# A change to a kernel

A Trainium2 kernel in raw Bass. Each change is traced through the code before it is run; then its result is given, and at the end why.

## The inputs

From the reference program:

~~~python
kernel_name = 'mk_conv_preact_d4_conv_nchw256_r2_007c32'
~~~

The reference program's inputs, by name, type and shape:

~~~text
x: float32 [2, 128, 48, 48]
L0_conv_pw_w: float32 [128, 128]
L0_conv_off_w: float32 [18, 128]
L0_conv_off_b: float32 [18]
L0_conv_dw_w: float32 [128, 3, 3]
L1_conv_w1: float32 [32, 128]
L1_conv_b1: float32 [32]
L1_conv_gamma: float32 [32]
L1_conv_beta: float32 [32]
L1_conv_w2: float32 [6272, 32]
L1_conv_b2: float32 [6272]
L2_conv_w_om: float32 [27, 128, 3, 3]
L2_conv_b_om: float32 [27]
L2_conv_w_dc: float32 [128, 128, 3, 3]
L2_conv_b_dc: float32 [128]
L3_conv_Wq: float32 [128, 128]
L3_conv_Wk: float32 [128, 128]
L3_conv_Wv: float32 [128, 128]
L3_conv_Wo: float32 [128, 128]
~~~

## The kernel

This version passes the check below. Parts that the changes do not touch are left out, as marked.

~~~python
from contextlib import ExitStack
import numpy as np
import concourse.bass as bass
from concourse import mybir
F32 = mybir.dt.float32
BF16 = mybir.dt.bfloat16
I32 = mybir.dt.int32
ALU = mybir.AluOpType
ACT = mybir.ActivationFunctionType
AX = mybir.AxisListType
B, C, H, W = 2, 128, 48, 48
S = H * W
N = B * S
GROUP = 4
ROWS = 8
CH = ROWS * W
NCH = S // CH
BANK = 512
K2 = 9
PW = 50
QT = 20
QN = QT * 128
GUARD = 64
TROWS = QN + GUARD
CORNERS = (0, 1, PW, PW + 1)
TILES = S // 128
SLOTS = 2
K7 = 7
TAPS = K7 * K7
RED = 32
IW = W + K7 - 1
IN = IW * IW
RP = 3 * RED
WQ = 4
HEADS, HD = 8, 16
NH = B * HEADS
KT = S // 128
# ... lines 38 to 49 stand in the diff
    def link(self, ins):
        self.count += 1
        ins.then_inc(self.sem, 1)
        self.eng.wait_ge(self.sem, self.base + self.count)
def semaphores(ctx, nc, prefix, names):
    return {n: ctx.enter_context(nc.semaphore(f"{prefix}_{n}")) for n in names.split()}
GN_SEMS = "stats means var std norm gchain gst "
def norm_vector(nc, dve, s, t, write):
    chain = Chain(dve, s["gchain"])
    for b in range(B):
        for q in range(NCH):
            last = nc.vector.bn_stats(t["bst"][:, b, q, :], t["x"][:, b * S + q * CH:b * S + (q + 1) * CH])
    chain.link(last)
    for b in range(B):
        last = nc.vector.bn_aggr(t["mv"][:, b, :], t["bst"][:, b, :, :].rearrange("p q e -> p (q e)"))
    chain.link(last)
    chain.link(nc.vector.tensor_tensor(t["msq"][:, :], t["mv"][:, :, 0], t["mv"][:, :, 0], ALU.mult))
    nc.vector.tensor_tensor(t["mv"][:, :, 1], t["mv"][:, :, 1], t["msq"][:, :], ALU.add).then_inc(s["stats"], 1)
    dve.wait_ge(s["means"], 1)
    chain.link(nc.vector.tensor_copy(t["gm"][:, :, :].rearrange("p b e -> p (b e)"), t["ps"][:, 0, 0:2 * B]))
    chain.link(nc.vector.tensor_tensor(t["msq"][:, :], t["gm"][:, :, 0], t["gm"][:, :, 0], ALU.mult))
    nc.vector.tensor_tensor(t["var"][:, :], t["gm"][:, :, 1], t["msq"][:, :], ALU.subtract).then_inc(s["var"], 1)
    dve.wait_ge(s["std"], 1)
    chain.link(nc.vector.reciprocal(t["rstd"][:, :], t["std"][:, :]))
# ... lines 74 to 77 left out
    nc.tensor.matmul(t["ps"][:, 0, 0:2 * B], t["gavg"][:, :], t["mv"][:, :, :].rearrange("p b e -> p (b e)"),
                     start=True, stop=True).then_inc(s["means"], 1)
# ... lines 80 to 82 left out
def window(img, b, r, ky, kx):
    at = (ROWS * r + ky) * PW + kx
    return img[:, b, at:at + ROWS * PW].rearrange("p (r w) -> p r w", w=PW)[:, :, 0:W]
SAMPLE_SEMS = GN_SEMS + ("zeroed pw_mm image off_mm offs tok_mm tok ot_mm mask chain index table0 table1 "
                         "gap gaps copied gather0 gather1 first_corner summed turned_mm turned out_mm added diag passed")
def sampling_layer(nc, g, modulated):
    R = 27 if modulated else 18
    with ExitStack() as ctx:
        def sb(name, shape, dt=F32):
            return ctx.enter_context(nc.sbuf_tensor(f"l{2 * modulated}_{name}", shape, dt))
        s = semaphores(ctx, nc, f"l{2 * modulated}", SAMPLE_SEMS)
        t = g
        ps = g["ps"]
# ... lines 96 to 122 left out
        with nc.Block() as block:
            @block.gpsimd
            def _(pool):
                nc.gpsimd.memset(gap[:, :], 0.0).then_inc(s["gap"], 1)
                nc.gpsimd.memset(img[:, :, :], 0.0).then_inc(s["zeroed"], 1)
                def tile(b, i, slot):
# ... lines 129 to 133 left out
                    pool.sem_inc(s["passed"], 1)
# ... lines 135 to 139 left out
                for b in range(B):
                    pool.wait_ge(filled[b], 16 * len(CORNERS))
                    pool.wait_ge(s["index"], b + 1)
# ... lines 143 to 146 left out
            def _(sp):
                sp.wait_ge(s["gap"], 1)
                for b in range(B):
                    sp.dma_start(table[b][0:GUARD, :], gap[:, :]).then_inc(s["gaps"], 16)
                    sp.dma_start(table[b][QN:TROWS, :], gap[:, :]).then_inc(s["gaps"], 16)
                sp.wait_ge(s["gaps"], 16 * 2 * B)
                for b in range(B):
                    sp.wait_ge(s["tok"], (b + 1) * QT // 4)
# ... lines 155 to 159 left out
                for b in range(B):
                    sp.wait_ge(filled[b], 16 * len(CORNERS))
            @block.scalar
            def _(act):
                norm_scalar(nc, act, s, t)
                act.wait_ge(s["zeroed"], 1)
                for b in range(B):
# ... lines 167 to 183 left out
                    if modulated:
                        act.wait_ge(s["ot_mm"], b + 1)
# ... lines 186 to 189 left out
                act.sem_inc(s["turned"], SLOTS)
                with act.Fori(0, B * TILES // 2) as turn:
                    for slot in range(SLOTS):
                        i = turn * SLOTS + slot
                        act.wait_ge(gather[slot], turn * (16 * K2) + 16 * K2)
# ... lines 195 to 206 left out
            def _(dve):
# ... lines 208 to 221 left out
                        last = nc.vector.tensor_scalar(wk[:, k, :], g["ident"][:, :], g["dw"][:, k:k + 1], None,
                                                       ALU.mult)
                    last.then_inc(s["diag"], 1)
                chain = Chain(dve, s["chain"])
                for b in range(B):
                    dve.wait_ge(s["ot_mm"], b + 1)
# ... lines 228 to 252 left out
                    last.then_inc(s["index"], 1)
                    dve.wait_ge(s["index"], b + 1)
                dve.sem_inc(s["summed"], 3 * SLOTS)
                dve.sem_inc(s["added"], SLOTS)
                with dve.Fori(0, B * TILES // 2) as turn:
# ... lines 258 to 269 left out
                    for slot in range(SLOTS):
# ... lines 271 to 273 left out
                        if modulated:
                            ins = nc.vector.scalar_tensor_tensor(xt, ps[:, 6 + slot, 0:128], g["b_dc"][:, 0:1], xt,
                                                                 ALU.add, ALU.add)
                        else:
                            ins = nc.vector.tensor_tensor(xt, ps[:, 6 + slot, 0:128], xt, ALU.add)
                        ins.then_inc(s["added"], 1)
            @block.tensor
            def _(pe):
                norm_tensor(nc, pe, s, t)
                for b in range(B):
# ... lines 284 to 305 left out
                    for q in range(QT // 4):
# ... lines 307 to 309 left out
                        for j in range(4):
                            at = (4 * q + j) * 128
# ... lines 312 to 315 left out
                    for i in range(TILES):
                        at = b * S + i * 128
                        last = nc.tensor.transpose(ps[:, 6 + b, i * R:(i + 1) * R], offc[:, at:at + 128],
                                                   g["ident"][0:R, 0:R])
                    last.then_inc(s["ot_mm"], 1)
                pe.wait_ge(s["tok"], B * QT // 4)
                pe.wait_ge(s["index"], B)
                if not modulated:
                    pe.wait_ge(s["diag"], 1)
                pe.sem_inc(s["turned_mm"], SLOTS)
                pe.sem_inc(s["out_mm"], SLOTS)
# ... lines 327 to 344 left out
def involution_layer(nc, g):
    with ExitStack() as ctx:
        def sb(name, shape, dt=F32):
            return ctx.enter_context(nc.sbuf_tensor(f"l1_{name}", shape, dt))
        s = semaphores(ctx, nc, "l1", INV_SEMS)
        ps = g["ps"]
# ... lines 351 to 361 left out
        rest = sb("rest", [RP, 2, CH])
# ... lines 363 to 367 left out
        PAIRS = B * NCH // 2
        TP, RW = 2 * TAPS, 2 * K7
        with nc.Block() as block:
            @block.gpsimd
            def _(pool):
                nc.gpsimd.memset(pad[:, :, :], 0.0).then_inc(s["zeroed"], 1)
                with pool.Fori(0, PAIRS) as pair:
                    for row in range(RW):
# ... lines 376 to 384 left out
                        pool.wait_ge(s["psum"], pair * (4 * RW) + (4 * row + 2))
                        add(0, 2)
                        pool.wait_ge(s["dsum"], pair * RW + (row + 1))
                        add(4, 6)
            @block.scalar
            def _(act):
# ... lines 391 to 404 left out
                for n in range(B * NCH + 1):
                    if n < B * NCH:
                        src = red[:, n * CH:(n + 1) * CH]
                        if n >= 2:
                            act.wait_ge(s["rest"], n - 1)
# ... lines 410 to 413 left out
                    if n:
                        m = n - 1
                        act.wait_ge(s["rest"], m + 1)
# ... lines 417 to 420 left out
            def _(dve):
# ... lines 422 to 437 left out
                nc.vector.tensor_tensor(shift[:, :], g["beta"][:, :], shift[:, :], ALU.subtract).then_inc(s["rnorm"], 1)
                for n in range(B * NCH + 1):
                    if n < B * NCH:
                        at = slice(n * CH, (n + 1) * CH)
# ... lines 442 to 446 left out
                        nc.vector.tensor_tensor(rest[:, n % 2, :], relu[:, n % 2, :], first[:, n % 2, :],
                                                ALU.subtract).then_inc(s["rest"], 1)
                    if n:
                        m = n - 1
                        at = slice(m * CH, (m + 1) * CH)
                        dve.wait_ge(s["second"], m + 1)
                        nc.vector.tensor_tensor(mov_b[2 * RED:RP, at], rest[2 * RED:RP, m % 2, :],
                                                mov_a[2 * RED:RP, at], ALU.subtract).then_inc(s["prepared"], 1)
                dve.wait_ge(s["padded"], B)
                dve.sem_inc(s["products"], RING)
                dve.sem_inc(s["added"], 1)
# ... lines 458 to 461 left out
                def rows(pair, b, r2, first):
                    for row in range(RW):
                        half, ky = divmod(row, K7)
                        dve.wait_ge(s["acc_mm"], pair * RW + (row + 1))
                        for kx in range(K7):
                            dve.wait_ge(s["wgt_mm"], pair * TP + (row * K7 + kx + 1))
                            src = flat[:, bass.ds(b * IN + r2 * (2 * ROWS * IW) + (half * ROWS + ky) * IW,
                                                  ROWS * IW)] \
                                .rearrange("p (r w) -> p r w", w=IW)[:, :, kx:kx + W]
                            nc.vector.tensor_tensor(
                                prod[:, row % 2, kx, :].rearrange("p (r w) -> p r w", w=W),
                                ps[:, kx, 0:CH].rearrange("p (r w) -> p r w", w=W), src, ALU.mult) \
                                .then_inc(s["products"], 1)
                        dve.wait_ge(s["products"], pair * TP + (row * K7 + K7 - 1 + RING))
                        nc.vector.tensor_tensor(prod[:, row % 2, 4, :], prod[:, row % 2, 4, :],
                                                prod[:, row % 2, 5, :], ALU.add).then_inc(s["dsum"], 1)
                        if row == 1 and not first:
                            dve.wait_ge(s["acc_mm"], pair * RW + 2)
                            into_x(pair * 2 - 1)
                        if row == K7 + 1:
                            dve.wait_ge(s["acc_mm"], pair * RW + (K7 + 2))
                            into_x(pair * 2)
# ... lines 484 to 488 left out
                dve.wait_ge(s["acc_mm"], PAIRS * RW + 2)
                into_x(B * NCH - 1)
            @block.tensor
            def _(pe):
# ... lines 493 to 502 left out
                pe.sem_inc(s["acc_mm"], 2)
                def weights(pair, row, kx):
                    tap, k = row * K7 + kx, row * K7 % TAPS + kx
                    at = bass.ds(pair * (2 * CH) + (row // K7) * CH, CH)
                    pe.wait_ge(s["products"], pair * TP + (tap + 1))
                    nc.tensor.matmul(ps[:, kx, 0:CH], g["wgt_a"][:, k * 128:(k + 1) * 128], mov_a[:, at],
                                     start=True, stop=False)
                    nc.tensor.matmul(ps[:, kx, 0:CH], g["wgt_b"][:, k * 128:(k + 1) * 128], mov_b[:, at],
                                     start=False, stop=True).then_inc(s["wgt_mm"], 1)
                def add(pair, row):
                    pe.wait_ge(s["psum"], pair * (4 * RW) + (4 * row + 4))
                    if row % K7 == 0:
                        pe.wait_ge(s["added"], pair * 2 + (row // K7 + 1))
                    for j in (0, 4):
                        last = nc.tensor.matmul(ps[:, ACC, 0:CH], g["ident"][:, :], prod[:, row % 2, j, :],
                                                start=(row % K7 == 0 and j == 0),
                                                stop=(row % K7 == K7 - 1 and j == 4))
                    last.then_inc(s["acc_mm"], 1)
                def rows(pair, first):
                    for row in range(RW):
                        for kx in range(K7):
                            weights(pair, row, kx)
                            if kx == 1 and not (first and row < 2):
                                add(pair, row - 2)
                rows(0, True)
                with pe.Fori(1, PAIRS) as pair:
# ... lines 529 to 537 stand in the diff
            return ctx.enter_context(nc.sbuf_tensor(f"l3_{name}", shape, dt))
        s = semaphores(ctx, nc, "l3", ATT_SEMS)
        ps = g["ps"]
        xg = sb("xg", [128, N])
        part = sb("part", [128, 2, 3, S], BF16)
# ... lines 543 to 587 stand in the diff
                    sp.dma_start(out[b, :, r * CH:(r + 1) * CH], g["x"][:, c * CH:(c + 1) * CH]).then_inc(s["saved"], 16)
                sp.wait_ge(s["saved"], 16 * B * NCH)
            @block.gpsimd
            def _(pool):
# ... lines 592 to 608 stand in the diff
                    n1, n2, n3 = (nsp[:, slot, :, i] for i in range(3))
                    chain.link(nc.gpsimd.tensor_copy(n1, nm[:, slot, :]))
                    chain.link(nc.gpsimd.tensor_tensor(nr[:, slot, :], nm[:, slot, :], n1, ALU.subtract))
# ... lines 612 to 643 stand in the diff
                        .then_inc(s["z_in"], 1)
            @block.scalar
            def _(act):
                norm_scalar(nc, act, s, g)
                for b in range(B):
                    for side in range(2):
                        for r in range(NCH):
                            n = (2 * b + side) * NCH + r
                            act.wait_ge(s["proj"], n + 1)
                            if b and r == 0:
                                act.wait_ge(s["stored"], 16 * 3 * 2 * b)
                            nc.scalar.activation(part[:, side, 0, r * CH:(r + 1) * CH], ps[:, n % 2, 0:CH],
                                                 ACT.Copy, scale=HD ** -0.5 if side == 0 else 1.0) \
                                .then_inc(s["part1"], 1)
                for n in range(N // 128):
                    b, t = divmod(n, TILES)
                    act.wait_ge(s["v_mm"], n + 1)
                    nc.scalar.copy(v_all[:, b * HEADS:(b + 1) * HEADS, t, :],
# ... lines 662 to 695 stand in the diff
                        act.wait_ge(s["z_mm"], c - 1)
                    nc.scalar.copy(z_t[:, c % 2, :], ps[:, c % 2, 0:CH]).then_inc(s["zt"], 1)
            @block.vector
            def _(dve):
                def write(b, mean, rstd):
                    return nc.vector.tensor_scalar(xg[:, b * S:(b + 1) * S], g["x"][:, b * S:(b + 1) * S],
                                                   mean, rstd, ALU.subtract, ALU.mult)
                norm_vector(nc, dve, s, g, write)
                for b in range(B):
# ... lines 705 to 756 stand in the diff
                    nc.vector.tensor_tensor(xt, ps[:, 2 + c % 2, 0:CH], xt, ALU.add).then_inc(s["z_added"], 1)
            @block.tensor
            def _(pe):
                norm_tensor(nc, pe, s, g)
                for b in range(B):
                    pe.wait_ge(s["norm"], b + 1)
                    for side in range(2):
                        for r in range(NCH):
                            n = (2 * b + side) * NCH + r
                            if n >= 2:
                                pe.wait_ge(s["part2"], 2 * n - 3)
                            nc.tensor.matmul(ps[:, n % 2, 0:CH], g["wqk"][:, side, :],
                                             xg[:, b * S + r * CH:b * S + (r + 1) * CH],
                                             start=True, stop=True).then_inc(s["proj"], 1)
                for n in range(N // 128):
                    if n >= 2:
                        pe.wait_ge(s["v_all"], n - 1)
                    nc.tensor.matmul(ps[:, 2 + n % 2, 0:128], xg[:, n * 128:(n + 1) * 128], g["wv"][:, :],
                                     start=True, stop=True).then_inc(s["v_mm"], 1)
                pe.wait_ge(s["part2"], 2 * 2 * B * NCH)
# ... lines 777 to 792 stand in the diff
                    for i in range(3):
                        last = nc.tensor.matmul(ps[KROWS:KROWS + MROWS, MISC, i * 128:(i + 1) * 128],
# ... lines 795 to 863 stand in the diff
                                     start=True, stop=True).then_inc(s["z_mm"], 1)
CONSTS = [
    ("ident", [128, 128]), ("gavg", [128, 128]), ("base", [128, TILES * 2 * K2]),
    ("pw", [128, 128]), ("off_w", [128, 18]), ("off_b", [18, 1]), ("dw", [128, K2]),
    ("w1", [128, RP]), ("b1", [RP, 1]), ("gamma", [RP, 1]), ("beta", [RP, 1]),
    ("w2", [WQ * RED, TAPS * C // WQ]), ("b2", [TAPS, C]),
    ("w_om", [128, K2, 27]), ("b_om", [27, 1]), ("w_dc", [128, K2, 128]), ("b_dc", [128, 1]),
    ("wqk", [128, 2, 128]), ("wv", [128, 128]), ("wo", [128, 128]),
]
def split_involution_weights(nc, g, ctx):
    M = TAPS * C // WQ
    g["wgt_a"] = ctx.enter_context(nc.sbuf_tensor("wgt_a", [RP + 1, TAPS * C], BF16))
    g["wgt_b"] = ctx.enter_context(nc.sbuf_tensor("wgt_b", [RP + 2, TAPS * C], BF16))
    with ExitStack() as tmp:
        s = semaphores(tmp, nc, "ws", "chain stacked")
        wp = [tmp.enter_context(nc.sbuf_tensor(f"wp{i}", [WQ * RED, M], BF16)) for i in range(3)]
        bp = [tmp.enter_context(nc.sbuf_tensor(f"bp{i}", [TAPS, C], BF16)) for i in range(3)]
        wr = tmp.enter_context(nc.sbuf_tensor("wr", [WQ * RED, M], F32))
        br = tmp.enter_context(nc.sbuf_tensor("br", [TAPS, C], F32))
        with nc.Block() as block:
            @block.vector
            def _(dve):
                chain = Chain(dve, s["chain"])
                for full, p, rest in ((g["w2"], wp, wr), (g["b2"], bp, br)):
                    chain.link(nc.vector.tensor_copy(p[0][:, :], full[:, :]))
                    chain.link(nc.vector.tensor_tensor(rest[:, :], full[:, :], p[0][:, :], ALU.subtract))
                    chain.link(nc.vector.tensor_copy(p[1][:, :], rest[:, :]))
                    chain.link(nc.vector.tensor_tensor(p[2][:, :], rest[:, :], p[1][:, :], ALU.subtract))
            @block.sync
            def _(sp):
                sp.wait_ge(s["chain"], 8)
                total = 0
                for dst, parts in ((g["wgt_a"], (0, 1, 0)), (g["wgt_b"], (2, 1, 0))):
                    for j, p in enumerate(parts):
                        for q in range(WQ):
                            sp.dma_start(dst[RED * j:RED * (j + 1), q * M:(q + 1) * M],
# ... lines 900 to 905 left out
                sp.wait_ge(s["stacked"], total)
def program(nc, x, consts, out, layers=(0, 1, 2, 3)):
    with ExitStack() as ctx:
# ... lines 909 to 913 left out
        g["ps"] = ctx.enter_context(nc.psum_tensor("ps", [128, 8, BANK], F32))
        g["loaded"] = ctx.enter_context(nc.semaphore("inputs_loaded"))
        g["load_total"] = 16 * (B + len(CONSTS)) + 1
        with nc.Block() as block:
            @block.sync
            def _(sp):
                for b in range(B):
                    sp.dma_start(g["x"][:, b * S:(b + 1) * S], x[b, :, :]).then_inc(g["loaded"], 16)
                for name, shape in CONSTS:
                    sp.dma_start(g[name][:], consts[name]).then_inc(g["loaded"], 16)
                sp.wait_ge(g["loaded"], g["load_total"])
            @block.gpsimd
            def _(pool):
                nc.gpsimd.memset(g['eps'][:, :], 1e-5).then_inc(g["loaded"], 1)
# ... lines 928 to 937 left out
def lay_out(i):
# ... lines 939 to 941 left out
    base = np.stack([pos[:, :, None] // W - 1 + tap // 3, pos[:, :, None] % W - 1 + tap % 3], -1)
# ... lines 943 to 973 left out
~~~

## The check

Each version is built for the chip and then run in the instruction-level simulator with its race detector on. The run must end, and the outputs must be finite and agree with the reference within bounds. A version can fail by a data race, a semaphore race, a deadlock, NaN or inf, wrong values, a read of memory that it has not written, or a refusal by the build. The simulator fills memory that was never written with NaN and refuses most reads of bytes that still belong to an earlier tile. The race detector takes semaphore waits and drains, with what follows from them, as order. Queue order serves between TensorE's matmuls and transposes, except in the row-tile case below; on another engine it does not order a compute instruction's write after an earlier compute instruction's read, whatever the distance. It also counts as data races, when nothing orders them, two engines on one PSUM bank and 32-partition quadrant, reads included; two matmuls from different row tiles of one tiling mode into one bank and quadrant; and two Pool instructions in which different Q7 cores both read or both write the same 16 partitions, the cores being counted from each operand's start partition. A wait on an engine's compute instruction covers its earlier compute instructions. Most reads of SBUF or PSUM bytes last written under another tensor's name are refused, padding included.

## Change 1, to the kernel above

~~~diff
--- before.py
+++ after.py
@@ -38,12 +38,13 @@
 QC = CH
 NQC = S // QC
 CHUNKS = NH * NQC
-PAIR = 2 * NQC
+CT = 4
+AHEAD = CT + 1
 Q_PARTS = (0, 0, 0, 1, 1, 2)
 K_PARTS = (0, 1, 2, 0, 1, 0)
 KROWS = len(Q_PARTS) * HD
 MROWS = 3
-ERING = 4
+ERING = 3
 class Chain:
     def __init__(self, eng, sem):
         self.eng, self.sem, self.count, self.base = eng, sem, 0, 0
@@ -529,9 +530,9 @@
                     rows(pair, False)
                 add(PAIRS, -2)
                 add(PAIRS, -1)
-ATT_SEMS = GN_SEMS + ("const proj part1 part2 split v_mm v_all stored loaded0 loaded1 v_slot st_mm exp av_mm "
-                      "a_mm max negmax nsplit rows_mm rows o_sb ot_mm ochain out z_in zt_mm zt z_mm z_added saved "
-                      "pchain passed")
+ATT_SEMS = GN_SEMS + ("const proj part1 part2 split v_mm v_all stored kmax0 kmax1 key0 key1 query0 query1 query2 "
+                      "v_slot st_mm exp av_mm a_mm max negmax nsplit rows_mm rows o_sb ot_mm ochain out z_in "
+                      "zt_mm zt z_mm z_added saved pchain passed")
 def attention_layer(nc, g, out):
     with ExitStack() as ctx:
         def sb(name, shape, dt=F32):
@@ -543,45 +544,76 @@
         rest = sb("rest", [128, 2, CH])
         v_all = sb("v_all", [128, NH, KT, HD])
         v_s = sb("v_s", [128, 2, KT, 32])
-        qs = sb("qs", [KROWS + MROWS, 2, S], BF16)
+        qs = sb("qs", [KROWS + MROWS, 3, CT * QC], BF16)
         ks = sb("ks", [KROWS + MROWS, 2, S], BF16)
-        e = sb("e", [128, ERING, QC])
+        ka = sb("ka", [KROWS, 2, S], BF16)
+        e = sb("e", [128, ERING, CT, QC])
         mx = sb("mx", [128, 2, 3, NQC])
         nm = sb("nm", [128, 2, 3])
         nr = sb("nr", [128, 2, 3])
         nsp = sb("nsp", [128, 2, 3, MROWS], BF16)
         identb = sb("identb", [128, 128], BF16)
-        o_s = sb("o_s", [128, 2, 96])
-        rec = sb("rec", [96, 4])
-        o_t = sb("o_t", [96, 1 + CHUNKS, 4, HD])
-        z_in = sb("z_in", [96, 2, 4, C])
+        o_s = sb("o_s", [128, QC])
+        rec = sb("rec", [128, 3, CT])
+        o_t = sb("o_t", [128, CT + CHUNKS, 3, HD])
+        z_in = sb("z_in", [128, 2, 3, C])
         z_t = sb("z_t", [128, 2, CH])
         stack = nc.dram_tensor("qk_parts", [2 * 3 * B * 128, S], BF16).ap()
-        ST, AB, AV, MISC = 0, 3, 5, 7
-        loaded = [s["loaded0"], s["loaded1"]]
-        LOADS = 16 * 2 * len(Q_PARTS)
+        ST, AB, AV, MISC = 0, 4, 6, 7
+        kmax = [s["kmax0"], s["kmax1"]]
+        key = [s["key0"], s["key1"]]
+        query = [s["query0"], s["query1"], s["query2"]]
+        KEY_LOADS = 16 * len(K_PARTS)
+        PIECES = [[(0, 0, 0, CT * QC)],
+                  [(0, CT * QC, 0, S - CT * QC), (1, 0, S - CT * QC, 2 * CT * QC - S)],
+                  [(1, 2 * CT * QC - S, 0, CT * QC)]]
+        BATCHES = len(PIECES)
+        PAIRS = NH // 2
+        UNITS = CT * KT
+        ROWS_AT = (1, 6, 10, 15)
+        TURN_AT = 3
         with nc.Block() as block:
             @block.sync
             def _(sp):
-                for b in range(B):
+                def store(b):
                     for side in range(2):
                         sp.wait_ge(s["split"], (2 * b + side + 1) * NCH)
                         for p in range(3):
                             r0 = (side * 3 + p) * B * 128 + b * 128
                             sp.dma_start(stack[r0:r0 + 128, :], part[:, side, p, :]).then_inc(s["stored"], 16)
-                sp.wait_ge(s["stored"], 16 * 3 * 2 * B)
-                def load(n, slot):
-                    for side, (tile, parts) in enumerate(((qs, Q_PARTS), (ks, K_PARTS))):
-                        for i, p in enumerate(parts):
-                            sp.dma_start(tile[HD * i:HD * (i + 1), slot, :],
-                                         stack[bass.ds(n * HD + (side * 3 + p) * B * 128, HD), :]) \
-                                .then_inc(loaded[slot], 16)
-                load(0, 0)
-                load(1, 1)
-                with sp.Fori(0, NH // 2 - 1) as m:
-                    for slot in range(2):
-                        sp.wait_ge(s["st_mm"], m * (2 * NQC * KT) + (slot + 1) * NQC * KT)
-                        load(m * 2 + (2 + slot), slot)
+                    sp.wait_ge(s["stored"], 16 * 3 * 2 * (b + 1))
+                def keys(n, tile, slot, sem):
+                    for i, p in enumerate(K_PARTS):
+                        sp.dma_start(tile[HD * i:HD * (i + 1), slot, :],
+                                     stack[bass.ds(n * HD + (3 + p) * B * 128, HD), :]).then_inc(sem[slot], 16)
+                def queries(m, k):
+                    for head, q0, at, n in PIECES[k]:
+                        for i, p in enumerate(Q_PARTS):
+                            sp.dma_start(qs[HD * i:HD * (i + 1), k, at:at + n],
+                                         stack[bass.ds(m * (2 * HD) + (head * HD + p * B * 128), HD), q0:q0 + n]) \
+                                .then_inc(query[k], 16)
+                store(0)
+                queries(0, 0)
+                keys(0, ka, 0, kmax)
+                queries(0, 1)
+                keys(0, ks, 0, key)
+                keys(1, ka, 1, kmax)
+                keys(1, ks, 1, key)
+                queries(0, 2)
+                store(1)
+                with sp.Fori(0, PAIRS - 1) as m:
+                    sp.wait_ge(s["a_mm"], m * (2 * NQC * KT) + NQC * KT)
+                    keys(m * 2 + 2, ka, 0, kmax)
+                    sp.wait_ge(s["st_mm"], m * (BATCHES * UNITS) + UNITS)
+                    queries(m + 1, 0)
+                    sp.wait_ge(s["a_mm"], m * (2 * NQC * KT) + 2 * NQC * KT)
+                    keys(m * 2 + 3, ka, 1, kmax)
+                    sp.wait_ge(s["st_mm"], m * (BATCHES * UNITS) + 2 * UNITS)
+                    keys(m * 2 + 2, ks, 0, key)
+                    queries(m + 1, 1)
+                    sp.wait_ge(s["st_mm"], m * (BATCHES * UNITS) + 3 * UNITS)
+                    queries(m + 1, 2)
+                    keys(m * 2 + 3, ks, 1, key)
                 for c in range(B * NCH):
                     sp.wait_ge(s["z_added"], c + 1)
                     b, r = divmod(c, NCH)
@@ -592,17 +624,26 @@
                 chain = Chain(pool, s["pchain"])
                 chain.link(nc.gpsimd.memset(v_s[:, :, :, HD:32], 0.0))
                 chain.link(nc.gpsimd.memset(ks[KROWS:KROWS + MROWS, :, :], 1.0))
-                chain.link(nc.gpsimd.memset(o_s[:, :, :], 1.0))
+                chain.link(nc.gpsimd.memset(o_s[:, :], 1.0))
                 chain.link(nc.gpsimd.tensor_copy(identb[:, :], g["ident"][:, :]))
                 nc.gpsimd.memset(v_s[:, :, :, HD:HD + 1], 1.0).then_inc(s["const"], 1)
+                for b in range(B):
+                    for side in range(2):
+                        for r in range(NCH):
+                            n = (2 * b + side) * NCH + r
+                            pool.wait_ge(s["part2"], 2 * n + 2)
+                            nc.gpsimd.tensor_tensor(part[:, side, 2, r * CH:(r + 1) * CH], rest[:, n % 2, :],
+                                                    part[:, side, 1, r * CH:(r + 1) * CH], ALU.subtract) \
+                                .then_inc(s["split"], 1)
                 pool.wait_ge(s["v_all"], N // 128)
+                pool.wait_ge(s["const"], 1)
+                pool.sem_inc(s["passed"], 1)
                 def take_v(n, slot):
                     nc.gpsimd.tensor_copy(
                         v_s[:, slot, :, 0:HD],
                         v_all[:, :, :, :].rearrange("p n t d -> p (n t d)")[:, bass.ds(n * (KT * HD), KT * HD)]
                         .rearrange("p (t d) -> p t d", d=HD)).then_inc(s["v_slot"], 1)
                 take_v(0, 0)
-                pool.wait_ge(s["const"], 1)
                 def split_max(ga, slot):
                     pool.wait_ge(s["negmax"], ga + 1)
                     pool.sem_inc(s["passed"], 1)
@@ -612,32 +653,35 @@
                     pool.sem_inc(s["passed"], 1)
                     chain.link(nc.gpsimd.tensor_copy(n2, nr[:, slot, :]))
                     nc.gpsimd.tensor_tensor(n3, nr[:, slot, :], n2, ALU.subtract).then_inc(s["nsplit"], 1)
-                split_max(0, 0)
-                split_max(1, 1)
+                for ga in range(AHEAD):
+                    if ga >= 2:
+                        pool.wait_ge(s["rows_mm"], ga - 1)
+                    split_max(ga, ga % 2)
                 def pair(m, last):
-                    for j in range(PAIR):
-                        gq = m * PAIR + j
-                        if j % NQC == 1 and not (last and j > NQC):
-                            n = m * 2 + j // NQC
-                            pool.wait_ge(s["av_mm"], n * (NQC * KT) + ERING)
+                    for k in range(BATCHES):
+                        if k == 0 or (k == 2 and not last):
+                            pool.wait_ge(s["av_mm"], m * (BATCHES * KT) + (k * KT + ERING))
                             pool.sem_inc(s["passed"], 1)
-                            take_v(n + 1, (j // NQC + 1) % 2)
-                        if not (last and j >= PAIR - 2):
-                            pool.wait_ge(s["rows_mm"], gq + 1)
-                            split_max(gq + 2, j % 2)
-                start, links = chain.count, 3 * PAIR
-                with pool.Fori(0, NH // 2 - 1) as m:
-                    chain.base = m * links
+                            take_v(m * 2 + 1 + k // 2, 1 - k // 2)
+                        for i in range(CT):
+                            ahead = k * CT + i + AHEAD
+                            if not (last and ahead >= 2 * NQC):
+                                pool.wait_ge(s["rows_mm"], m * (2 * NQC) + (ahead - 1))
+                                split_max(m * (2 * NQC) + ahead, ahead % 2)
+                start = chain.count
+                with pool.Fori(0, PAIRS - 1) as m:
+                    chain.base = m * (3 * 2 * NQC)
                     pair(m, False)
-                assert chain.count == start + links
-                chain.base, chain.count = 0, start + links * (NH // 2 - 1)
-                pair(NH // 2 - 1, True)
-                pool.wait_ge(s["out"], CHUNKS + 2)
+                links = chain.count - start
+                assert links == 3 * 2 * NQC
+                chain.base, chain.count = 0, start + links * (PAIRS - 1)
+                pair(PAIRS - 1, True)
+                pool.wait_ge(s["out"], PAIRS * BATCHES + 2)
                 for c in range(B * NCH):
                     b, r = divmod(c, NCH)
                     if c >= 2:
                         pool.wait_ge(s["zt_mm"], c - 1)
-                    g0 = 1 + b * HEADS * NQC + r
+                    g0 = CT + b * HEADS * NQC + r
                     nc.gpsimd.tensor_copy(
                         z_in[:, c % 2, :, :].rearrange("p i (h d) -> p i h d", d=HD),
                         o_t[:, g0:g0 + (HEADS - 1) * NQC + 1:NQC, :, :].rearrange("p h i d -> p i h d")) \
@@ -662,34 +706,36 @@
                                    ps[:, 2 + n % 2, 0:128].rearrange("p (h d) -> p h d", d=HD)) \
                         .then_inc(s["v_all"], 1)
                 act.wait_ge(s["const"], 1)
-                act.sem_inc(s["exp"], ERING)
-                act.sem_inc(s["o_sb"], 2)
-                def exp(step, bank, slot):
-                    act.wait_ge(s["st_mm"], step + 1)
+                act.sem_inc(s["exp"], CT)
+                def exp(step, i, slot):
+                    act.wait_ge(s["st_mm"], step * CT + (i + 1))
                     act.wait_ge(s["av_mm"], step + 1)
-                    nc.scalar.activation(e[:, slot, :], ps[:, ST + bank, 0:QC], ACT.Exp).then_inc(s["exp"], 1)
-                def rows(gr, head_slot, c):
+                    nc.scalar.activation(e[:, slot, i, :], ps[:, ST + i, 0:QC], ACT.Exp).then_inc(s["exp"], 1)
+                def rows(gr, slot, i):
                     act.wait_ge(s["rows_mm"], gr + 1)
-                    nc.scalar.copy(qs[KROWS:KROWS + MROWS, head_slot, c * QC:(c + 1) * QC],
+                    nc.scalar.copy(qs[KROWS:KROWS + MROWS, slot, i * QC:(i + 1) * QC],
                                    ps[KROWS:KROWS + MROWS, MISC, 0:QC]).then_inc(s["rows"], 1)
-                rows(0, 0, 0)
-                for kt in range(2):
-                    exp(kt, kt, kt)
+                for i in range(CT):
+                    rows(i, 0, i)
+                for i in range(CT):
+                    exp(0, i, 0)
                 def pair(m, last):
-                    for j in range(PAIR):
-                        gq = m * PAIR + j
-                        end = last and j == PAIR - 1
+                    for k in range(BATCHES):
+                        gb = m * BATCHES + k
+                        end = last and k == BATCHES - 1
                         for kt in range(KT):
-                            if not (end and kt + 2 >= KT):
-                                exp(gq * KT + (kt + 2), (kt + 2) % 3, (j * KT + kt + 2) % ERING)
-                            if kt == 7 and not end:
-                                rows(gq + 1, ((j + 1) // NQC) % 2, (j + 1) % NQC)
-                        act.wait_ge(s["av_mm"], gq * KT + KT + ERING)
-                        act.wait_ge(s["ot_mm"], gq + 1)
-                        nc.scalar.copy(o_s[:, j % 2, :], ps[:, AV + j % 2, 0:96]).then_inc(s["o_sb"], 1)
-                with act.Fori(0, NH // 2 - 1) as m:
+                            if not (end and kt == KT - 1):
+                                for i in range(CT):
+                                    exp(gb * KT + (kt + 1), i, (kt + 1) % ERING)
+                            if kt in ROWS_AT and not end:
+                                i = ROWS_AT.index(kt)
+                                rows(gb * CT + (CT + i), (k + 1) % BATCHES, i)
+                        act.wait_ge(s["av_mm"], gb * KT + (KT + ERING))
+                        act.wait_ge(s["ot_mm"], gb + 1)
+                        nc.scalar.copy(o_s[:, :], ps[:, AV, 0:QC]).then_inc(s["o_sb"], 1)
+                with act.Fori(0, PAIRS - 1) as m:
                     pair(m, False)
-                pair(NH // 2 - 1, True)
+                pair(PAIRS - 1, True)
                 for c in range(B * NCH):
                     act.wait_ge(s["zt_mm"], c + 1)
                     if c >= 2:
@@ -705,52 +751,56 @@
                     for side in range(2):
                         for r in range(NCH):
                             n = (2 * b + side) * NCH + r
-                            p0, p1, p2 = (part[:, side, i, r * CH:(r + 1) * CH] for i in range(3))
+                            p0, p1 = (part[:, side, i, r * CH:(r + 1) * CH] for i in range(2))
                             dve.wait_ge(s["part1"], n + 1)
+                            if n >= 2:
+                                dve.wait_ge(s["split"], n - 1)
                             nc.vector.scalar_tensor_tensor(rest[:, n % 2, :], ps[:, n % 2, 0:CH],
                                                            HD ** -0.5 if side == 0 else 1.0, p0,
                                                            ALU.mult, ALU.subtract).then_inc(s["part2"], 1)
                             dve.wait_ge(s["part2"], 2 * n + 1)
                             nc.vector.tensor_copy(p1, rest[:, n % 2, :]).then_inc(s["part2"], 1)
-                            dve.wait_ge(s["part2"], 2 * n + 2)
-                            nc.vector.tensor_tensor(p2, rest[:, n % 2, :], p1, ALU.subtract).then_inc(s["split"], 1)
                 dve.sem_inc(s["max"], 2)
-                dve.sem_inc(s["out"], 1)
-                def reduce(ga, slot, kt):
-                    dve.wait_ge(s["a_mm"], ga * KT + kt + 1)
-                    nc.vector.tensor_reduce(mx[:, slot, kt // NQC, kt % NQC:kt % NQC + 1],
-                                            ps[:, AB + kt % 2, 0:CH], AX.X, ALU.max).then_inc(s["max"], 1)
-                    if kt == KT - 1:
-                        dve.wait_ge(s["max"], ga * KT + KT + 2)
+                def reduce(ga, slot, u):
+                    dve.wait_ge(s["a_mm"], ga * KT + (u + 1))
+                    nc.vector.tensor_reduce(mx[:, slot, u // NQC, u % NQC:u % NQC + 1],
+                                            ps[:, AB + u % 2, 0:CH], AX.X, ALU.max).then_inc(s["max"], 1)
+                    if u == KT - 1:
+                        dve.wait_ge(s["max"], ga * KT + (KT + 2))
                         nc.vector.tensor_reduce(nm[:, slot, :], mx[:, slot, :, :], AX.X, ALU.max, negate=True) \
                             .then_inc(s["negmax"], 1)
-                for ga in range(2):
-                    for kt in range(KT):
-                        reduce(ga, ga, kt)
-                def normalise(at, chunk):
+                for ga in range(AHEAD):
+                    if ga >= 2:
+                        dve.wait_ge(s["nsplit"], ga - 1)
+                    for u in range(KT):
+                        reduce(ga, ga % 2, u)
+                def normalise(at):
                     dve.wait_ge(s["ot_mm"], at + 1)
-                    o4 = ps[0:96, MISC, 0:128].rearrange("p (j d) -> p j d", d=32)
-                    nc.vector.reciprocal(rec[:, :], o4[:, :, HD]).then_inc(s["ochain"], 1)
+                    sums = ps[:, MISC, 0:3 * 128].rearrange("p (t i d) -> p t i d", t=3, d=32)
+                    nc.vector.reciprocal(rec[:, :, :], sums[:, :, :, HD]).then_inc(s["ochain"], 1)
                     dve.wait_ge(s["ochain"], at + 1)
+                    size = CT * 3 * HD
                     nc.vector.tensor_tensor(
-                        o_t[:, :, :, :].rearrange("p g j d -> p (g j d)")[:, bass.ds(at * (4 * HD), 4 * HD)]
-                        .rearrange("p (j d) -> p j d", d=HD),
-                        o4[:, :, 0:HD], rec[:, :].unsqueeze(2).to_broadcast([96, 4, HD]), ALU.mult) \
+                        o_t[:, :, :, :].rearrange("p g t d -> p (g t d)")[:, bass.ds(at * size, size)]
+                        .rearrange("p (i t d) -> p t i d", t=3, d=HD),
+                        sums[:, :, :, 0:HD], rec[:, :, :].unsqueeze(3).to_broadcast([128, 3, CT, HD]), ALU.mult) \
                         .then_inc(s["out"], 1)
                 def pair(m, last):
-                    for j in range(PAIR):
-                        gq = m * PAIR + j
+                    for k in range(BATCHES):
                         for kt in range(KT):
-                            if not (last and j >= PAIR - 2):
-                                if kt == 2:
-                                    dve.wait_ge(s["nsplit"], gq + 1)
-                                reduce(gq + 2, j % 2, kt)
-                            if kt == 10:
-                                normalise(gq, j)
-                with dve.Fori(0, NH // 2 - 1) as m:
+                            for i in range(CT):
+                                ahead, u = divmod(k * UNITS + kt * CT + i, KT)
+                                ahead += AHEAD
+                                if not (last and ahead >= 2 * NQC):
+                                    if u == 2:
+                                        dve.wait_ge(s["nsplit"], m * (2 * NQC) + (ahead - 1))
+                                    reduce(m * (2 * NQC) + ahead, ahead % 2, u)
+                                if kt == TURN_AT + 1 and i == 0:
+                                    normalise(m * BATCHES + k)
+                with dve.Fori(0, PAIRS - 1) as m:
                     pair(m, False)
-                pair(NH // 2 - 1, True)
-                normalise(CHUNKS, 0)
+                pair(PAIRS - 1, True)
+                normalise(PAIRS * BATCHES)
                 for c in range(B * NCH):
                     dve.wait_ge(s["z_mm"], c + 1)
                     xt = g["x"][:, c * CH:(c + 1) * CH]
@@ -777,16 +827,25 @@
                 pe.wait_ge(s["v_all"], N // 128)
                 pe.wait_ge(s["const"], 1)
                 pe.sem_inc(s["av_mm"], ERING)
-                def scores(step, bank, head_slot, c, kt):
-                    pe.wait_ge(s["exp"], step + 2)
-                    nc.tensor.matmul(ps[:, ST + bank, 0:QC], ks[:, head_slot, kt * 128:(kt + 1) * 128],
-                                     qs[:, head_slot, c * QC:(c + 1) * QC], start=True, stop=True) \
+                def scores(m, step, chunk, kt):
+                    i = chunk % CT
+                    if chunk % NQC == 0 and kt == 0:
+                        pe.wait_ge(key[chunk // NQC % 2], m * KEY_LOADS + (chunk // NQC // 2 + 1) * KEY_LOADS)
+                    pe.wait_ge(s["exp"], step * CT + (i + 1))
+                    nc.tensor.matmul(ps[:, ST + i, 0:QC], ks[:, chunk // NQC % 2, kt * 128:(kt + 1) * 128],
+                                     qs[:, chunk // CT % BATCHES, i * QC:(i + 1) * QC], start=True, stop=True) \
                         .then_inc(s["st_mm"], 1)
-                def by_query(ga, head_slot, c, u):
-                    pe.wait_ge(s["max"], ga * KT + u + 1)
-                    q0 = c * QC + (u // NQC) * 128
-                    nc.tensor.matmul(ps[:, AB + u % 2, 0:CH], qs[0:KROWS, head_slot, q0:q0 + 128],
-                                     ks[0:KROWS, head_slot, (u % NQC) * CH:(u % NQC + 1) * CH],
+                def by_query(m, chunk, u):
+                    if chunk % CT == 0 and u == 0:
+                        turn, slot = divmod(chunk // CT, BATCHES)
+                        loads = 16 * len(Q_PARTS) * len(PIECES[slot])
+                        pe.wait_ge(query[slot], m * loads + (turn + 1) * loads)
+                    if chunk % NQC == 0 and u == 0:
+                        pe.wait_ge(kmax[chunk // NQC % 2], m * KEY_LOADS + (chunk // NQC // 2 + 1) * KEY_LOADS)
+                    pe.wait_ge(s["max"], m * (2 * NQC * KT) + (chunk * KT + u + 1))
+                    q0 = chunk % CT * QC + (u // NQC) * 128
+                    nc.tensor.matmul(ps[:, AB + u % 2, 0:CH], qs[0:KROWS, chunk // CT % BATCHES, q0:q0 + 128],
+                                     ka[:, chunk // NQC % 2, (u % NQC) * CH:(u % NQC + 1) * CH],
                                      start=True, stop=True).then_inc(s["a_mm"], 1)
                 def rows(gr, slot):
                     pe.wait_ge(s["nsplit"], gr + 1)
@@ -795,69 +854,72 @@
                                                 nsp[:, slot, i, :], identb[:, :], start=True, stop=True,
                                                 tile_position=(0, KROWS))
                     last.then_inc(s["rows_mm"], 1)
-                pe.wait_ge(s["loaded0"], LOADS)
-                for ga in range(2):
+                def turn_sums(gb):
+                    for i in range(3):
+                        last = nc.tensor.transpose(ps[:, MISC, i * 128:(i + 1) * 128], o_s[:, i * 128:(i + 1) * 128],
+                                                   g["ident"][:, :])
+                    last.then_inc(s["ot_mm"], 1)
+                for ga in range(AHEAD):
                     for u in range(KT):
-                        by_query(ga, 0, ga, u)
-                rows(0, 0)
-                pe.wait_ge(s["rows"], 1)
-                for kt in range(2):
-                    scores(kt, kt, 0, 0, kt)
+                        by_query(0, ga, u)
+                    if ga:
+                        if ga >= 2:
+                            pe.wait_ge(s["rows"], ga - 1)
+                        rows(ga - 1, (ga - 1) % 2)
+                pe.wait_ge(s["rows"], CT)
+                for i in range(CT):
+                    scores(0, 0, i, 0)
                 def pair(m, last):
-                    for j in range(PAIR):
-                        gq = m * PAIR + j
-                        end = last and j == PAIR - 1
-                        if j % NQC == 0:
-                            pe.wait_ge(s["v_slot"], m * 2 + (j // NQC + 1))
-                        pe.wait_ge(s["o_sb"], gq + 1)
+                    for k in range(BATCHES):
+                        gb = m * BATCHES + k
+                        end = last and k == BATCHES - 1
+                        if k < 2:
+                            pe.wait_ge(s["v_slot"], m * 2 + (k + 1))
                         for kt in range(KT):
-                            if kt + 2 < KT:
-                                scores(gq * KT + (kt + 2), (kt + 2) % 3, (j // NQC) % 2, j % NQC, kt + 2)
-                            elif not end:
-                                if kt + 2 == KT:
-                                    pe.wait_ge(s["rows"], gq + 2)
-                                scores(gq * KT + (kt + 2), (kt + 2) % 3, ((j + 1) // NQC) % 2, (j + 1) % NQC,
-                                       kt + 2 - KT)
-                            if not (last and j >= PAIR - 2):
-                                head, c = divmod(j + 2, NQC)
-                                if c == 0 and kt == 0:
-                                    pe.wait_ge(loaded[head % 2], m * LOADS + LOADS * (1 + head // 2))
-                                by_query(gq + 2, head % 2, c, kt)
-                            pe.wait_ge(s["exp"], gq * KT + (kt + 1 + ERING))
-                            for i in range(4):
+                            if kt == KT - 1 and not end:
+                                pe.wait_ge(s["rows"], gb * CT + 2 * CT)
+                            for i in range(CT):
+                                if kt + 1 < KT:
+                                    scores(m, gb * KT + (kt + 1), k * CT + i, kt + 1)
+                                elif not end:
+                                    scores(m, gb * KT + KT, (k + 1) * CT + i, 0)
+                                ahead, u = divmod(k * UNITS + kt * CT + i, KT)
+                                if not (last and ahead + AHEAD >= 2 * NQC):
+                                    by_query(m, ahead + AHEAD, u)
+                            pe.wait_ge(s["exp"], gb * UNITS + (CT * (kt + 1) + CT))
+                            if kt == 0:
+                                pe.wait_ge(s["o_sb"], gb + 1)
+                            for i in range(CT):
                                 last_mm = nc.tensor.matmul(
-                                    ps[32 * i:32 * i + 32, AV + j % 2, 0:96], v_s[:, (j // NQC) % 2, kt, :],
-                                    e[:, (j * KT + kt) % ERING, 96 * i:96 * (i + 1)],
+                                    ps[32 * i:32 * i + 32, AV, 0:QC], v_s[:, (k * CT + i) // NQC, kt, :],
+                                    e[:, kt % ERING, i, :],
                                     start=(kt == 0), stop=(kt == KT - 1), tile_position=(0, 32 * i))
                             last_mm.then_inc(s["av_mm"], 1)
-                            if kt == 5 and not end:
-                                pe.wait_ge(s["out"], gq + 1)
-                                rows(gq + 1, (j + 1) % 2)
-                            if kt == 9:
+                            if kt in ROWS_AT and not end:
+                                i = ROWS_AT.index(kt)
+                                pe.wait_ge(s["rows"], gb * CT + (CT + i))
+                                pe.wait_ge(s["out"], gb + (kt > TURN_AT) + 1)
+                                rows(gb * CT + (CT + i), (CT + i) % 2)
+                            if kt == TURN_AT:
                                 if not end:
-                                    pe.wait_ge(s["rows"], gq + 2)
-                                turn_sums(gq, (j + 1) % 2)
-                def turn_sums(at, slot):
-                    pe.wait_ge(s["o_sb"], at + 2)
-                    pe.wait_ge(s["out"], at + 1)
-                    nc.tensor.transpose(ps[0:96, MISC, 0:128], o_s[:, slot, :], g["ident"][:, :]) \
-                        .then_inc(s["ot_mm"], 1)
-                with pe.Fori(0, NH // 2 - 1) as m:
+                                    pe.wait_ge(s["rows"], gb * CT + (CT + 1))
+                                turn_sums(gb)
+                pe.sem_inc(s["o_sb"], 1)
+                pe.sem_inc(s["out"], 1)
+                with pe.Fori(0, PAIRS - 1) as m:
                     pair(m, False)
-                pair(NH // 2 - 1, True)
-                turn_sums(CHUNKS, (CHUNKS - 1) % 2)
-                pe.wait_ge(s["out"], CHUNKS + 2)
-                pe.wait_ge(s["exp"], CHUNKS * KT + ERING)
-                pe.wait_ge(s["o_sb"], CHUNKS + 2)
+                pair(PAIRS - 1, True)
+                pe.wait_ge(s["o_sb"], PAIRS * BATCHES + 1)
+                turn_sums(PAIRS * BATCHES)
                 for c in range(B * NCH):
                     b, r = divmod(c, NCH)
                     if c >= 2:
                         pe.wait_ge(s["zt"], c - 1)
                         pe.wait_ge(s["z_added"], c - 1)
                     pe.wait_ge(s["z_in"], c + 1)
-                    for i in range(4):
-                        last = nc.tensor.transpose(ps[:, c % 2, 96 * i:96 * (i + 1)], z_in[:, c % 2, i, :],
-                                                   g["ident"][0:96, 0:96])
+                    for i in range(3):
+                        last = nc.tensor.transpose(ps[:, c % 2, i * 128:(i + 1) * 128], z_in[:, c % 2, i, :],
+                                                   g["ident"][:, :])
                     last.then_inc(s["zt_mm"], 1)
                     pe.wait_ge(s["zt"], c + 1)
                     nc.tensor.matmul(ps[:, 2 + c % 2, 0:CH], g["wo"][:, :], z_t[:, c % 2, :],
~~~

### Trace

**1.** The diff, hunk by hunk.
- Constants: CT=4, AHEAD=5, ERING=3.
- Semaphores: kmax, key and query replace loaded.
- Tiles: `qs` has three slots of 1536, `ka` is new, `e` is [128,3,4,384], and `o_s`, `rec`, `o_t`, `z_in` are reshaped. Banks are ST 0-3, AB 4-5, AV 6, MISC 7.
- SP: `store` is split, with piecewise loads.
- Pool: takes over the third split part, plus new `take_v` and `split_max` timing.
- ACT: four exps per step, rows at kt 1, 6, 10, 15, one `o_s` copy per batch.
- DVE: batched `reduce` and `normalise`.
- PE: `scores`, `by_query`, AV, `turn_sums`, a new tail, and 128-wide z transposes.

**2.** Does it still fit? `ka` adds 9216 bytes, `e` grows 6144 to 18432, `o_s` 768 to 1536, `o_t` shrinks 12416 to 9600. `qs` stays at 9216. The printed attention tiles come to about 126 KB, and x and constants to about 36 KB, against 208 KiB. Space is sufficient.

**3.** Split parts. Pool writes part 2 after `part2 >= 2n+2`. DVE reuses `rest[:, n % 2]` after `split >= n-1`, so n=2 waits for Pool's n=0. The b=1 overwrite waits `stored >= 96` on ACT, and the other writers follow through part1 and part2. SP stores after `split >= 6` and later multiples. This closes.

**4.** Loads. The pieces are head 0 0:1536; head 0 1536:2304 with head 1 0:768; head 1 768:2304. The query thresholds per turn are 96, 192, 96, matching the increments. In pair m, `queries(m+1, 0)` waits for the 72 scores of batch 0, and the next `by_query` on that slot is chunk 12, issued in batch 1 from unit 54 (kt 13). `keys(2m+2, ka)` waits a_mm m*216+108, which is the last use by head 0. `ks` slot 0 reloads after batch 1, where head 0 ends, and is needed at kt 17 of batch 2. Neither a stale overwrite nor a circular wait appears.

**5.** Score and exp ring. `exp` starts at 4; scores at step t, bank i, wait for 4t+i+1, meaning exp i of step t-1. AV at kt waits `gb*72+4(kt+1)+4`, meaning all four exps of this step. `av_mm` starts at 3 and exp waits t+1, so step t-3 has released slot t%3. Since 18 is divisible by 3, kt%3 stays consistent between batches. The last trip, step 431, uses slot 2 after `av_mm >= 432`.

**6.** AV bank 6. At kt=0 PE waits `o_sb >= gb+1`. The start value 1 plus gb copies means the copy of batch gb-1 has finished. Four column tiles write four quadrants, so all 128 partitions are written before ACT copies them. The copy waits `av_mm >= gb*18+21`.

**7.** Maximum pipeline. `by_query` unit n waits max n+1, from a start of 2, so the same bank's reduce is done. Chunk 4gb+5 finishes by kt 4 and its rows are due at kt 6; chunk 4gb+6 by kt 8, rows at kt 10; chunk 4gb+7 by kt 13, rows at kt 15. Pool's split waits rows_mm two chunks back. DVE waits nsplit at u=2 before reusing nm. Before the loop, rows 0 to 3 are issued and `rows >= 4` is awaited. No deadlock is seen here.

**8.** `take_v`. Slot 1 is filled after `av_mm >= 54m+3`, all of the previous pair; slot 0 after 54m+39, two batches later. PE needs v_slot 2m+1 and 2m+2. Both values are reachable and the slots are free.

**9.** MISC, bank 7, is shared by row matmuls, the turn and `normalise`. In a middle batch, rows at kt=1 wait `out >= gb+1`, which is normalise(gb-1) done given the start value of 1. The turn at kt=3 waits `rows >= 4gb+5`, which is ACT's read. Rows at kt=6 wait `out >= gb+2`, which is normalise(gb). These cover the middle trips.

**10.** What about the last batch, gb=23, where `end` is true? Its turn writes MISC at kt=3. The last row copy was covered by `rows >= 96` in batch 22, and normalise(22) by the batch 22 wait `out >= 24`. So turn 23 is ordered. DVE then runs normalise(23): `dve.wait_ge(s["ot_mm"], at + 1)`, then `reciprocal` and `tensor_tensor` read `ps[:, MISC, 0:384]`, ending with out at 25.

**11.** Which wait puts turn 24 after those reads? The old `turn_sums` had `pe.wait_ge(s["out"], at + 1)`; the new function has no wait. In batch 23 the row block with its `out` wait is guarded by `not end`. `by_query` is absent there too, since ahead+5 is at least 13, so no `max` wait helps. The tail reads:
`pe.wait_ge(s["o_sb"], PAIRS * BATCHES + 1)` then `turn_sums(PAIRS * BATCHES)`.
o_sb reaches 25 from ACT's copy of batch 23.

**12.** Could ACT carry the order indirectly? Its copy waits `av_mm` and `ot_mm >= 24`, both raised by PE. Its last-batch exps wait `st_mm` and `av_mm`, again PE. PE's remaining waits in that batch are on `exp`, from ACT. Neither engine waits on DVE after turn 23. Pool's `out >= 26` wait comes later and requires turn 24 itself. Thus normalise(23)'s reads of bank 7, all partitions, and turn 24's transposes into the same words are unordered. The timing gap of about fourteen kt steps is not an order. The Trainium skill's PSUM page calls for a semaphore guard by bank and quadrant between engines; this pair has none.

**13.** Remaining places. Turn 0 transposes the ones in `o_s`, written by Pool before `const`. `normalise` lays data out as (i t d) with 96 elements per batch, matching `g0 = CT + ...`. Pool's `out >= 26` equals 1+25. The z phase reuses banks 0-3 after `o_sb >= 25`, which covers ACT's exps.

**14.** Nothing found stops the build or the earlier run, and values would probably be right in time. The missing `out` wait before the final turn is present on every schedule as an unordered PE write against a DVE read of MISC. The forecast is a data race reported at that final transpose.

Verdict before the run: it fails with a data race (chance of passing: 6 in 100).

### Result

The version failed with a data race.

~~~text
PsumBankConflict: PSUM bank conflict (core 0): PE WRITE(ps) and the earlier DVE READ(ps) both use PSUM bank 7, partitions 0-31, and nothing orders them: the earlier instruction is DVE instruction #4852 and engine PE is only synchronized with DVE instructions through #4850.
Prior Instruction I-10331 : DVE TensorTensor wait:S[l3_ochain]>=24 out=[dt.float32@l3_o_t_set+4416:[[4800, 128], [16, 3], [48, 4], [1, 16]]] in=[dt.float32@ps_set+3584:[[4096, 128], [32, 12], [1, 16]], dt.float32@l3_rec_set:[[12, 128], [1, 12], [0, 16]]] op=AluOpType.mult  update:S[l3_out]++1
Current Instruction I-14220 :  PE Matmult wait:S[l3_o_sb]>=25 out=[dt.float32@ps_set+3584:[[4096, 128], [1, 128]]] in=[dt.float32@c_ident_set:[[128, 128], [1, 128]], dt.float32@l3_o_s_set:[[384, 128], [1, 128]]] start_tensor_calc=True stop_tensor_calc=True is_transpose=True tile_size=(128, 128) tile_position=(0, 0) 
~~~

## Trying a fix

Steps 10 to 12 found it: `l3_ochain>=24` marks `normalise(23)`, whose `tensor_tensor` reads bank 7, and `l3_o_sb>=25` marks the PE transpose of turn 24. PE must wait for `out` at 25, the PE's initial 1 plus 24 DVE increments, before the final `turn_sums`.

~~~diff
--- before.py
+++ after.py
@@ -911,4 +911,5 @@
                 pair(PAIRS - 1, True)
                 pe.wait_ge(s["o_sb"], PAIRS * BATCHES + 1)
+                pe.wait_ge(s["out"], PAIRS * BATCHES + 1)
                 turn_sums(PAIRS * BATCHES)
                 for c in range(B * NCH):
~~~

The wait at 25 completes `normalise(23)` before turn 24 writes MISC. Through `ot_mm`, it also orders the last overwrite of `rec`. It needs only turn 23, so it makes no circular wait, and the 26th increment follows turn 24. Earlier turns are covered by the row waits, and the z phase's banks by `o_sb`. The remaining risk is a fault in the tail that the stopped run never reached; its printed counts agree, so passing is likely. Chance of passing: 90 in 100.

The patched version passed the check.

The run confirms that the added wait removes the reported conflict and that no further fault shows in the tail that the stopped run had not reached; the patched version was not run on a chip. The patch cures the fault. It gives up only the overlap of turn 24 with `normalise(23)`, which share bank 7. The same wait inside `turn_sums` would also order every turn, but earlier turns already have the row block's `out` waits.

## Why change 1 failed

The rule is that two engines' accesses to one PSUM bank and quadrant need a wait between them. The check states it, and the Trainium skill's PSUM page agrees: guard by bank and quadrant. Before the change, `pe.wait_ge(s["out"], at + 1)` stood inside `turn_sums`, so it also held for the call after the loop.

On a chip an overlap would raise `PSUM_COLLISION` or overwrite sums still being read. The read falls due about fourteen `kt` steps earlier, so whether they meet is unclear (not run).

The trace in hindsight. Steps 10 to 12 decided it, and they hold. Step 2 has "`o_t` shrinks 12416 to 9600": with HD = 16 the tile goes from 97·4·16·4 = 24832 to 100·3·16·4 = 19200 bytes. Its "about 126 KB" is also wrong: the printed attention tiles sum to 145684 bytes. With about 36 KB more for x and constants they still fit in about 208 KiB, left-out tiles aside. Step 13 has "96 elements per batch": `size = CT * 3 * HD` is 192, and the message's offset 4416 is 23·192. The first result settles that the program builds and that nothing was reported before the final transpose. The patched version's pass supports the closures in steps 3 to 9.

To carry over. When a wait is moved out of a helper into code guarded by `not end`, check the last batch and each call after the loop: find the wait, or the chain of waits, that orders the helper's PSUM write after the other engine's last access to that bank and quadrant.
